# Filler matmuls on the tensor engine around the second group-norm statistics, between layer 0 and layer 1

A Trainium2 kernel in raw Bass, reviewed for correctness before it was run.

## The reference

~~~python
import numpy as np
import jax
import jax.numpy as jnp
def _softmax(x, axis=-1):
    return jax.nn.softmax(x, axis=axis)
def _gelu(x):
    return jax.nn.gelu(x, approximate=True)
def _silu(x):
    return jax.nn.silu(x)
def _sigmoid(x):
    return jax.nn.sigmoid(x)
def _layernorm(x, axis=-1, eps=1e-5):
    m = jnp.mean(x, axis=axis, keepdims=True)
    v = jnp.var(x, axis=axis, keepdims=True)
    return (x - m) / jnp.sqrt(v + eps)
def _scatter_add(tgt, idx, src, axis=0):
    return tgt.at[idx].add(src)
def _segment_sum(src, seg, n):
    return jax.ops.segment_sum(src, seg, n)
kernel_name = 'mk_conv_preact_d2_conv_nchw16_c7ac28'
def setup_inputs(seed: int = 0):
    np.random.seed(seed)
    _w = jnp.asarray
    def _rec_inputs():
        import jax
        import jax.numpy as jnp
        _gk = jax.random.key(seed)
        x = -0.000125 + 0.9999 * jax.random.normal(jax.random.fold_in(_gk, 1), (8, 16, 512, 512), jnp.float32)
        return x
    x = _rec_inputs()
    def _L0_conv_setup():
        import jax, jax.numpy as jnp
        import numpy as np
        from jax import lax
        K = 3
        P = 1
        _CONV_PAD = K - 1 - P
        def _rconv(a, w):
            return lax.conv_general_dilated(a, w, window_strides=(1, 1), padding=[(_CONV_PAD, _CONV_PAD), (_CONV_PAD, _CONV_PAD)], dimension_numbers=('NCHW', 'OIHW', 'NCHW'))
        key = jax.random.key(seed)
        k1, k2, k3, k4, k5 = jax.random.split(key, 5)
        N, C_IN, C_OUT, H, W = (8, 16, 16, 512, 512)
        x = jax.random.normal(k1, (N, C_IN, H, W), dtype=jnp.float32)
        scale = 1.0 / np.sqrt(C_IN * K * K)
        w_real = jax.random.normal(k2, (C_IN, C_OUT, K, K), dtype=jnp.float32) * scale
        w_imag = jax.random.normal(k3, (C_IN, C_OUT, K, K), dtype=jnp.float32) * scale
        b_real = jax.random.normal(k4, (C_OUT,), dtype=jnp.float32) * scale
        b_imag = jax.random.normal(k5, (C_OUT,), dtype=jnp.float32) * scale
        return {'x': x, 'w_real': w_real, 'w_imag': w_imag, 'b_real': b_real, 'b_imag': b_imag}
    _L0_conv_all = _L0_conv_setup()
    _L0_conv_in = {k: v for k, v in _L0_conv_all.items() if k in ('w_real', 'w_imag', 'b_real', 'b_imag', )}
    del _L0_conv_all
    def _L1_conv_setup():
        import jax, jax.numpy as jnp
        import numpy as np
        from jax import lax
        KERNEL_SIZE = 15
        def _mean_filter(x, k):
            B, C, H, W = x.shape
            pad = k // 2
            kh = jnp.ones((1, 1, k, 1), x.dtype) / k
            kw = jnp.ones((1, 1, 1, k), x.dtype) / k
            xr = x.reshape(B * C, 1, H, W)
            y = lax.conv_general_dilated(xr, kh, (1, 1), [(pad, pad), (0, 0)])
            y = lax.conv_general_dilated(y, kw, (1, 1), [(0, 0), (pad, pad)])
            return y.reshape(B, C, H, W)
        key = jax.random.key(seed)
        x = jax.random.normal(key, (8, 16, 512, 512), dtype=jnp.float32)
        return {'x': x}
    _L1_conv_all = _L1_conv_setup()
    _L1_conv_in = {k: v for k, v in _L1_conv_all.items() if k in ()}
    del _L1_conv_all
    return {
        "x": x,
        "L0_conv_w_real": _L0_conv_in["w_real"],
        "L0_conv_w_imag": _L0_conv_in["w_imag"],
        "L0_conv_b_real": _L0_conv_in["b_real"],
        "L0_conv_b_imag": _L0_conv_in["b_imag"],
    }
def reference(x, L0_conv_w_real, L0_conv_w_imag, L0_conv_b_real, L0_conv_b_imag):
    import jax
    import jax.numpy as jnp
    def _L0_conv_ref(x, w_real, w_imag, b_real, b_imag):
        import jax, jax.numpy as jnp
        import numpy as np
        from jax import lax
        K = 3
        P = 1
        _CONV_PAD = K - 1 - P
        def _rconv(a, w):
            return lax.conv_general_dilated(a, w, window_strides=(1, 1), padding=[(_CONV_PAD, _CONV_PAD), (_CONV_PAD, _CONV_PAD)], dimension_numbers=('NCHW', 'OIHW', 'NCHW'))
        X = jnp.fft.rfftn(x, axes=(-2, -1), norm='backward')
        Xr, Xi = (jnp.real(X), jnp.imag(X))
        wr = jnp.transpose(jnp.flip(w_real, axis=(-2, -1)), (1, 0, 2, 3))
        wi = jnp.transpose(jnp.flip(w_imag, axis=(-2, -1)), (1, 0, 2, 3))
        Yr = _rconv(Xr, wr) - _rconv(Xi, wi) + b_real[:, None, None]
        Yi = _rconv(Xr, wi) + _rconv(Xi, wr) + b_imag[:, None, None]
        Y = lax.complex(Yr, Yi)
        return jnp.fft.irfftn(Y, axes=(-2, -1), norm='backward')
    def _L1_conv_ref(x):
        import jax, jax.numpy as jnp
        import numpy as np
        from jax import lax
        KERNEL_SIZE = 15
        def _mean_filter(x, k):
            B, C, H, W = x.shape
            pad = k // 2
            kh = jnp.ones((1, 1, k, 1), x.dtype) / k
            kw = jnp.ones((1, 1, 1, k), x.dtype) / k
            xr = x.reshape(B * C, 1, H, W)
            y = lax.conv_general_dilated(xr, kh, (1, 1), [(pad, pad), (0, 0)])
            y = lax.conv_general_dilated(y, kw, (1, 1), [(0, 0), (pad, pad)])
            return y.reshape(B, C, H, W)
        return _mean_filter(x, KERNEL_SIZE)
    def _gn(v, G=8, eps=1e-5):
        B_, C_, H_, W_ = v.shape
        g = v.reshape(B_, G, C_ // G, H_, W_)
        m = jnp.mean(g, axis=(2, 3, 4), keepdims=True)
        s = jnp.var(g, axis=(2, 3, 4), keepdims=True)
        return ((g - m) / jnp.sqrt(s + eps)).reshape(v.shape)
    def _ln_c(v, eps=1e-6):
        m = jnp.mean(v, axis=1, keepdims=True)
        s = jnp.var(v, axis=1, keepdims=True)
        return (v - m) / jnp.sqrt(s + eps)
    def _ln_t(v, eps=1e-5):
        m = jnp.mean(v, axis=-1, keepdims=True)
        s = jnp.var(v, axis=-1, keepdims=True)
        return (v - m) / jnp.sqrt(s + eps)
    def _to_tokens(v):
        B_, C_, H_, W_ = v.shape
        return v.reshape(B_, C_, H_ * W_).transpose(0, 2, 1)
    def _from_tokens(t, like):
        B_, C_, H_, W_ = like.shape
        return t.transpose(0, 2, 1).reshape(B_, C_, H_, W_)
    x = x + _L0_conv_ref(_gn(x), L0_conv_w_real, L0_conv_w_imag, L0_conv_b_real, L0_conv_b_imag)
    x = x + _L1_conv_ref(_gn(x))
    return x
_drawn_inputs = setup_inputs
def setup_inputs(seed=0):
    import zlib
    import numpy as np
    out = dict(_drawn_inputs(seed))
    spreads = {}
    factors = {'L0_conv_b_real': 200.0, 'L0_conv_b_imag': 200.0}
    for name, (base, spread) in spreads.items():
        noise = np.random.default_rng([zlib.crc32(name.encode()), seed]).standard_normal(out[name].shape)
        drawn = base * np.exp(spread * noise) if base else spread * noise
        out[name] = jnp.asarray(drawn.astype(out[name].dtype))
    for name, factor in factors.items():
        out[name] = (out[name] * factor).astype(out[name].dtype)
    return out
~~~

## The kernel before

This version passed the check below.

Parts that the change does not touch are left out, as marked.

~~~python
import itertools
from contextlib import ExitStack
import numpy as np
import concourse.bass as bass
from concourse import mybir
F32 = mybir.dt.float32
F16 = mybir.dt.float16
ALU = mybir.AluOpType
ACT = mybir.ActivationFunctionType
P = 128
B, C, H, W = 8, 16, 512, 512
HB = P // C
HL = HB // 2
HP = P // 2
T = H // HB
GROUP = 2 * HB
HALF = W // 2
NZ = 5
HZ = HALF + 8
K = 15
R = K // 2
EPS = 1e-5
CHUNK = 4
NCH = T // CHUNK
CASTS = [("vector", 0), ("gpsimd", 4), ("vector", 1), ("gpsimd", 5), ("vector", 2), ("vector", 3)]
SCRATCH = 16
NDIFF = T - 1
NTURN = 4
COPIES = 5
LAG = 16
NQ = W // P
BAND = P + 2 * R
BOX_SCALE = 16.0
PRIMED = 1
ROW_SCALE = 32.0
MAT_SCALE = 2048.0
TAB_SCALE = 65536.0
NS = 3
USES = [len(range(s, T // 2, NS)) for s in range(NS)]
NU = 3 * C
NV = P
QUARTER = HALF // 4
NG = 8
RB = 4
GROUP_T = 4
REC = 12 * HP + P
WRAP_SCALE = 4096.0
LOWER = [("base", 0), ("base", 1), ("cosine", 0), ("cosine", 1), ("cosine", 2),
         ("base", 2), ("wrap", 3), ("sine", 0), ("sine", 1), ("sine", 2)]
UPPER = [("base", 0), ("base", 1), ("sine", 0), ("sine", 1), ("sine", 2),
         ("base", 2), ("cosine", 0), ("cosine", 1), ("cosine", 2), ("wrap", 3)]
TABLES = ["ident", "prev", "next_", "group_mean", "cosw",
          "to_virtual", "from_virtual", "stack_virtual", "low_rows", "c_mask", "trig_h", "trig_swapped", "virt_h",
          "hilbert_kernel", "hl_mask", "ends", "no_row", "hilbert32", "wrap_h16", "ident16", "hl_mask16", "hb_mask16", "band16", "hilbert16"]
IN_DRAM = ("hilbert_kernel", "wrap_h16", "no_row")
def tables():
# ... lines 57 to 104 left out
    out = {
        "ident": eye, "prev": prev, "next_": nxt,
        "group_mean": (c[:, None] // 2 == c[None, :] // 2) / GROUP,
        "hilbert16": split(hil * TAB_SCALE)[..., 0:HALF], "hilbert32": hil,
        "cosw": np.broadcast_to(np.cos(th * wsep), (P, *wsep.shape)),
        "to_virtual": tov, "from_virtual": fromv,
        "ident16": eye, "band16": box,
        "stack_virtual": stackv.reshape(NV, P), "wrap_h16": wrap.reshape(T, P, P),
        "low_rows": np.repeat([low for _, low, _ in kinds], C)[:, None],
# ... lines 114 to 120 left out
        "hilbert_kernel": np.tile(kern(np.arange(W)), (P, 1)),
# ... lines 122 to 124 left out
def build(nc, x, w_real, w_imag, b_real, b_imag, tab, bd_dram, out):
    x_v = x.rearrange("b c (s hl t) w -> b s c hl (t w)", s=2, hl=HL)
    out_v = out.rearrange("b c (s hl t) w -> b s c hl (t w)", s=2, hl=HL)
    with ExitStack() as ctx:
        def sb(name, shape, dt=F32):
            return ctx.enter_context(nc.sbuf_tensor(name, shape, dt))
        def sem(name):
            return ctx.enter_context(nc.semaphore(name))
        img = sb("img", [P, T, W])
        tb = {n: sb(n, list(tab[n].shape), tab[n].dtype) for n in TABLES if n not in IN_DRAM}
        vmat = sb("vmat", [NV, 12, NV], F16)
        cosw, sinw = tb["cosw"][:, :, QUARTER:], tb["cosw"][:, :, 0:HALF]
        arena = sb("arena", [P, 16 * W])
        piece = [arena[:, i * W:(i + 1) * W] for i in range(16)]
# ... lines 139 to 156 left out
        STAGED = 12 * HP
        GROUPS = T // GROUP_T
        BY_VECTOR = [g for g in range(2, GROUPS) if g % 2 == 1 or g == 2]
        STORES = [len(range(s, GROUPS, len(stage))) for s in range(len(stage))]
# ... lines 161 to 188 left out
        h_odd = ctx.enter_context(nc.psum_tensor("h_odd", [P, W], F32))
        h_ps = ctx.enter_context(nc.psum_tensor("h_ps", [P, 2, W], F32))
        p0_own = [ctx.enter_context(nc.psum_tensor(f"p0_{i}", [P, W], F32)) for i in range(3)]
        p0 = [p0_own[0][:], h_ps[:, 1], p0_own[1][:], p0_own[2][:]]
        p1 = ctx.enter_context(nc.psum_tensor("p1", [P, W], F32))
        p2 = ctx.enter_context(nc.psum_tensor("p2", [P, W], F32))
# ... lines 195 to 270 left out
        def row_sum(engine, link, scr, out_, j):
            def part(f):
                return base[:, f, j].unsqueeze(1).broadcast_to([P, T, C])
            def trig(f):
                return tb["trig_swapped" if j % 2 else "trig_h"][:, f].unsqueeze(2).broadcast_to([P, T, C])
            link(engine.tensor_tensor(scr, part(1), trig(0), ALU.mult))
            link(engine.tensor_tensor(out_, scr, part(0), ALU.add))
# ... lines 278 to 281 left out
        def _(sp):
# ... lines 283 to 292 left out
            for n in TABLES:
                if n not in IN_DRAM:
                    sp.dma_start(tb[n][:], tab[n]).then_inc(tab_in, 16)
            def load(b, k):
                for i in range(2):
# ... lines 298 to 322 left out
                if g == 2:
                    sp.wait_ge(vmat_in, 96)
                    sp.wait_ge(setup_done, 1)
                    for t in range(T - LAG, T - LAG + CHUNK, 2):
                        load_pair(0, t)
                if g in BY_VECTOR:
                    sp.wait_ge(bd_made, BY_VECTOR.index(g) + 1)
                else:
                    sp.wait_ge(bd_made_act, g + 1 - len([v for v in BY_VECTOR if v < g]))
                sp.dma_start(bd_dram[g * GROUP_T:(g + 1) * GROUP_T, :, 0:STAGED].rearrange("t p r -> p t r"),
                             stage[g % 3][:, 0:GROUP_T * STAGED].rearrange("p (t r) -> p t r", t=GROUP_T)
                             ).then_inc(bd_stored[g % 3], 16)
            for s in range(len(stage)):
                sp.wait_ge(bd_stored[s], 16 * STORES[s])
            sp.wait_ge(wrap_stored, 16)
            sp.dma_start(tail, tab["hilbert_kernel"]).then_inc(bias_in, 16)
            def matrices(b):
                def fetch(t, s):
                    sp.dma_start(bd_all[:, s], bd_dram[t]).then_inc(bd_in[s], 16)
                def turn(t, s, first):
                    sp.wait_ge(g_split, b * T + t + (PRIMED + 1))
                    sp.sem_inc(split_seen, 1)
                    if first * NG + s >= 2:
                        sp.wait_ge(h_made, b * T + t + (PRIMED - 1))
                        sp.sem_inc(slot_seen, 1)
                    for i in range(2):
                        sp.dma_start_transpose(xT[s % 2][:, :, (1 - i) * HP:(2 - i) * HP],
                                               gp_flat[s][i * HP:(i + 1) * HP]).then_inc(xt_in[s % 2], 16)
                sp.wait_ge(uv_summed, PRIMED + (b + 1) * NCH)
                for t in range(RB):
                    fetch(t, t)
                for t in range(NG):
                    turn(t, t, 0)
                    if t > RB:
                        sp.wait_ge(p0_ready, b * T + (PRIMED + t - RB))
                        fetch(t - 1, (t - 1) % RB)
                with sp.Fori(1, T // NG) as i:
                    for s in range(NG):
                        turn(i * NG + s, s, 1)
                        sp.wait_ge(p0_ready, b * T + i * NG + (PRIMED + s - RB))
                        fetch(i * NG + s - 1, (s - 1) % RB)
                sp.wait_ge(p0_ready, (b + 1) * T + (PRIMED - RB))
                fetch(T - 1, (T - 1) % RB)
            def rows_before(b):
                def shifted(first, rows, signal):
                    to, at = across_all[:, first * W:(first + rows) * W], T - R + first
                    of = img[:, at:at + rows, :].rearrange("p t w -> p (t w)")
                    for hl in range(HL - 1):
                        sp.dma_start(to[hl + 1:P:HL], of[hl:P:HL]).then_inc(signal, 16)
                    sp.dma_start(to[HP:P:HL], of[HL - 1:HP:HL]).then_inc(signal, 16)
                sp.wait_ge(p0_ready, (b + 1) * T + PRIMED)
                sp.dma_start(across_all[0:HP:HL], tab["no_row"]).then_inc(before_in[0], 16)
                sp.wait_ge(x1_whole, (b + 1) * T - 3)
                shifted(0, 4, before_in[0])
                sp.wait_ge(x1_whole, (b + 1) * T)
                shifted(4, 3, before_in[1])
            def rows_after(b, part):
                first, rows = ((0, CHUNK), (CHUNK, R - CHUNK))[part]
                to = across_all[:, first * W:(first + rows) * W]
                of = img[:, first:first + rows, :].rearrange("p t w -> p (t w)")
                sp.wait_ge(turned, b * T + first + rows + 1)
                for hl in range(HL - 1):
                    sp.dma_start(to[hl:P:HL], of[hl + 1:P:HL]).then_inc(after_in[part], 16)
                sp.dma_start(to[HL - 1:HP:HL], of[HP:P:HL]).then_inc(after_in[part], 16)
                sp.dma_start(to[HP + HL - 1:P:HL], tab["no_row"][:, 0:rows * W]).then_inc(after_in[part], 16)
            with sp.Fori(0, B - 1) as b:
                matrices(b)
                rows_before(b)
                for j in range(T // 2):
                    if j == T // 2 - 2:
                        sp.wait_ge(loaded_pair[LAG // 2 - 1], b * 32 + 64)
                        sp.sem_inc(stores_held, 1)
                    store(b, j, j % NS)
                    if j in (0, 2):
                        rows_after(b, j // 2)
                    if j == 4:
                        sp.wait_ge(turned, b * T + 1)
                        sp.dma_start(tail, tab["hilbert_kernel"]).then_inc(bias_in, 16)
            matrices(B - 1)
            rows_before(B - 1)
            for j in range(T // 2):
                store(B - 1, j, j % NS)
                if j in (0, 2):
                    rows_after(B - 1, j // 2)
            for s in range(NS):
                sp.wait_ge(stored[s], PRIMED + 32 * B * USES[s])
        @block.tensor
        def _(pe):
            mm = nc.tensor.matmul
            pe.wait_ge(tab_in, 16 * len(tb))
            def group_mean(n):
                pe.wait_ge(s_mean, n)
                mm(c_ps[:, 16:17], tb["group_mean"][:], sc[:, 0:1], start=True, stop=True).then_inc(s_gmean, 1)
            def group_variance(n):
                pe.wait_ge(s_dev, n)
                mm(c_ps[:, 17:18], tb["group_mean"][:], sc[:, 3:4], start=True, stop=True).then_inc(s_gvar, 1)
            def virtual_scales(b):
                pe.wait_ge(s_scale, b * 2 + 1)
                mm(c_ps[0:NV, 18:20], tb["to_virtual"][:], sc[:, 8:10], start=True, stop=True).then_inc(s_vsum, 1)
            def input_statistics(b):
                pe.wait_ge(uv_kept, b + 1)
                for k in range(4):
                    m = mm(uvT_ps[:, k, :], uv32[:, k * P:(k + 1) * P], tb["ident"][:], start=True, stop=True)
                m.then_inc(vxt_made, 1)
                group_mean(b * 2 + 1)
                pe.wait_ge(vxt_kept, b + 1)
                for a in range(2):
                    if a == 1:
                        group_variance(b * 2 + 1)
                    for half in range(2):
                        k = 2 * (1 - a) + half
                        m = mm(h_ps[0:NV, a, 0:HALF + NZ], uvT[:, k, :], tb["hilbert32"][:, k, :],
                               start=(half == 0), stop=(half == 1))
                m.then_inc(vh_made, 1)
                virtual_scales(b)
            def hilbert(dst, row, cols):
                for a in range(2):
                    for half in range(2):
                        k = 2 * (1 - a) + half
                        for i, (lx, lt) in enumerate(((0, 0), (0, 1), (1, 0))):
                            m = mm(dst(a), row[:, 4 * lx + k, :],
                                   tb["hilbert16"][:, lt, k, 0:cols],
                                   start=(half == 0 and i == 0), stop=(half == 1 and i == 2))
                return m
            def product(dst, mat, j, parts, start, stop):
                for i, (lm, lp) in enumerate(((0, 0), (0, 1), (1, 0))):
                    m = mm(dst, mat(6 * lm + j), parts(lp), start=start and i == 0, stop=stop and i == 2)
                return m
            def edge_terms(mat, rows):
                def add(c0, c1, j, z, first, last):
                    for i, (lm, lp) in enumerate(((0, 0), (0, 1), (1, 0))):
                        m = mm(c_ps[0:rows, c0:c1], mat(6 * lm + j), z(lp), start=first and i == 0,
                               stop=last and i == 2, skip_group_check=True)
                    return m
                def opp(f):
                    return lambda l: hv[l][0:rows, :, HALF + f:HALF + f + 2].rearrange("p a f -> p f a")
                def same(f):
                    return lambda l: hv[l][0:rows, ::-1, HALF + f:HALF + f + 1]
                add(0, 4, 3, opp(0), True, False)
                add(2, 6, 5, opp(2), False, False)
                add(2, 4, 2, same(2), False, False)
                return add(2, 4, 4, same(4), False, True)
            def sum_part(b, q, part):
                k, r = q * 2 // CHUNK, q * 2 % CHUNK
                if part == 0:
                    wait_rows(pe, b, 2 * q)
                    if r == 0:
                        pe.wait_ge(uvw_ready, b * NCH + k + 1)
                cols = slice(part * HALF, (part + 1) * HALF)
                for i in range(2):
                    w = uvw[k % 2][:, 4 * (r + i):4 * (r + i) + 4, :].rearrange("p j c -> p (j c)")
                    m = mm(uv_ps[i * HP:(i + 1) * HP, cols], w, img[:, 2 * q + i, cols],
                           start=(q == 0 and part == 0), stop=(q == T // 2 - 1 and part == 1),
                           skip_group_check=True)
                if r == CHUNK - 2 and part == 1:
                    m.then_inc(uv_summed, 1)
            def sum_rows(b, k):
                for q in range(k * CHUNK // 2, (k + 1) * CHUNK // 2):
                    for part in range(2):
                        sum_part(b, q, part)
            def front_hilbert(b, i, s, first):
                n = b * T + i * NG + s
                pe.wait_ge(xt_in[s % 2], 32 * (b * (T // 2) + i * (NG // 2) + s // 2 + 1))
                if first * NG + s >= 1:
                    pe.wait_ge(h_split, PRIMED + n - 1)
                hilbert(lambda a: hrow_ps[s % 2][:, a * HALF:(a + 1) * HALF], xT[s % 2], HALF).then_inc(h_made, 1)
            def layer0(b):
                def vm(j):
                    return vmat[:, j, :]
                pe.wait_ge(vg_split, b + 1)
                pe.wait_ge(vh_split, b + 1)
                for pt, jg, jh in ((p1[:], 2, 3), (p2[:], 4, 5), (p0[0], 0, 1)):
                    product(pt[0:NV, :], vm, jg, lambda l: gp[3][0:NV, l, :], True, False)
                    product(pt[0:NV, :], vm, jh, lambda l: hv[l][:, :, 0:HALF], False, True)
                pe.wait_ge(vz_split, b + 1)
                edge_terms(vm, NV).then_inc(v_mixed, 1)
                pe.wait_ge(kappa_made, b + 1)
                for i in range(3):
                    for f in range(3):
                        m = mm(c_tab[:, i], block_mat[:, 3 * i + f, :], kappa[:, f], start=(f == 0), stop=(f == 2))
                m.then_inc(c_made, 1)
                front_hilbert(b, 0, 0, 0)
                pe.wait_ge(v_rows, b + 1)
                mm(p0[2], tb["stack_virtual"][:], vrow[0:NV, :, :], start=True, stop=True).then_inc(v_stacked, 1)
                def front(i, s, first):
                    if first * NG + s + 1 < T:
                        front_hilbert(b, i + (s + 1) // NG, (s + 1) % NG, first + (s + 1) // NG)
                def operands(s):
                    def half_terms(bank, j, i3, half, opens, closes):
                        lm, lp = ((0, 0), (0, 1), (1, 0))[i3]
                        rows = slice(half * HP, (half + 1) * HP)
                        for own in (True, False):
                            out_half = half if own else 1 - half
                            part = gp[s][rows, lp, :] if own else hp[s % RB][rows, lp]
                            m = mm(bank[out_half * HP:(out_half + 1) * HP, :],
                                   bd[s % RB][rows, 6 * lm + (j if own else j + 1), :], part,
                                   start=opens and i3 == 0, stop=closes and i3 == 2, skip_group_check=True)
                        return m
                    def wrap_terms(half, closes):
                        for out_half in (half, 1 - half):
                            m = mm(p0[s % RB][out_half * HP:(out_half + 1) * HP, :],
                                   wrap_mat[s % RB][half * HP:(half + 1) * HP, out_half * HP:(out_half + 1) * HP],
                                   wrap_row[half * HP:(half + 1) * HP, :], start=False, stop=closes,
                                   skip_group_check=True)
                        return m
                    return half_terms, wrap_terms
                def late_base(s, steps):
                    half_terms, wrap_terms = operands(s)
                    for i3 in steps:
                        if i3 < 3:
                            half_terms(p0[s % RB], 0, i3, 1, False, False)
                        else:
                            wrap_terms(1, True).then_inc(p0_ready, 1)
                def mix(i, s, first):
                    n = b * T + i * NG + s
                    half_terms, wrap_terms = operands(s)
                    def lower(r):
                        kind, i3 = LOWER[r]
                        if kind == "base":
                            half_terms(p0[s % RB], 0, i3, 0, True, False)
                        elif kind == "wrap":
                            if first == 0 and s == 0:
                                pe.wait_ge(v_wrap, b + 1)
                                pe.sem_inc(mix_step, 1)
                            wrap_terms(0, False).then_inc(p0_half, 1)
                        elif kind == "cosine":
                            m = half_terms(p1[:], 2, i3, 0, True, False)
                            if i3 == 2:
                                m.then_inc(p1_half, 1)
                        else:
                            m = half_terms(p2[:], 4, i3, 0, False, True)
                            if i3 == 2:
                                m.then_inc(p2_ready, 1)
                    def upper(r):
                        kind, i3 = UPPER[r]
                        if kind == "base" or kind == "wrap":
                            if first * NG + s > 0:
                                late_base((s - 1) % NG, (i3,))
                        elif kind == "sine":
                            m = half_terms(p2[:], 4, i3, 1, True, False)
                            if i3 == 2:
                                m.then_inc(p2_half, 1)
                        else:
                            m = half_terms(p1[:], 2, i3, 1, False, True)
                            if i3 == 2:
                                m.then_inc(p1_ready, 1)
                    pe.wait_ge(bd_in[s % RB], 16 * (b * (T // RB) + i * (NG // RB) + s // RB + 1))
                    pe.wait_ge(h_split, PRIMED + n + 1)
                    if first * NG + s >= RB:
                        pe.wait_ge(x1_done, PRIMED + n - (RB - 1))
                    if first * NG + s > 0:
                        pe.wait_ge(p0_half, n)
                    pe.sem_inc(mix_step, 1)
                    for r in range(10):
                        if r == min(LOWER.index(("cosine", 0)), UPPER.index(("sine", 0))):
                            pe.wait_ge(t1_done, PRIMED + n)
                            pe.wait_ge(t2_done, PRIMED + n)
                            pe.sem_inc(mix_step, 1)
                        if r == UPPER.index(("cosine", 0)):
                            pe.wait_ge(p1_half, n + 1)
                            pe.sem_inc(mix_step, 1)
                        if r == LOWER.index(("sine", 0)):
                            pe.wait_ge(p2_half, n + 1)
                            pe.sem_inc(mix_step, 1)
                        lower(r)
                        upper(r)
                front(0, 0, 0)
                mix(0, 0, 0)
                for s in range(1, NG):
                    front(0, s, 0)
                    if s == 1:
                        pe.wait_ge(c_kept, b + 1)
                        pe.wait_ge(v_means, b + 1)
                        for j in range(3):
                            m = mm(c_ps[:, 40 + 2 * j:42 + 2 * j], tb["from_virtual"][:, j, :], vmean[:],
                                   start=True, stop=True)
                        m.then_inc(v_meant, 1)
                    if s == RB - 1:
                        pe.wait_ge(known_made, b + 1)
                    mix(0, s, 0)
                with pe.Fori(1, T // NG - 1) as i:
                    for s in range(NG):
                        front(i, s, 1)
                        mix(i, s, 1)
                for s in range(NG):
                    front(T // NG - 1, s, T // NG - 1)
                    mix(T // NG - 1, s, T // NG - 1)
                pe.wait_ge(p0_half, (b + 1) * T)
                pe.sem_inc(mix_step, 1)
                late_base(NG - 1, range(4))
                group_mean(b * 2 + 2)
                group_variance(b * 2 + 2)
            def layer1(b, follow):
                def turn_first():
                    for k in range(NQ):
                        cols = slice(k * P, (k + 1) * P)
                        mm(turned_ps[0][:, k, :], head[:, cols], tb["ident"][:], start=True, stop=False)
                        m = mm(turned_ps[0][:, k, :], tail[:, cols], tb["prev"][:], start=False, stop=True)
                    m.then_inc(turned, 1)
                def turn_step(u):
                    if u >= NTURN:
                        pe.wait_ge(low_done, b * T + u - (NTURN - 1))
                    pe.wait_ge(scaled_row, b * NDIFF + u)
                    for k in range(NQ):
                        m = nc.tensor.transpose(turned_ps[u % NTURN][:, k, :], diff_row(u)[:, k * P:(k + 1) * P],
                                                tb["ident"][:])
                    m.then_inc(turned, 1)
                def box_row(u):
                    pe.wait_ge(low_done, b * T + u + 1)
                    pe.wait_ge(row_out, PRIMED + b * T + u)
                    for k in range(NQ):
                        lo, hi = max(k * P - R, 0), min(k * P + P + R, W)
                        for l in range(2):
                            m = mm(p0[0][:, lo:hi], parts[u % 3][:, l, k, :],
                                   tb["band16"][:, lo - k * P + R:hi - k * P + R],
                                   start=(u == 0 and k == 0 and l == 0),
                                   stop=(u == T - 1 and k == NQ - 1 and l == 1), skip_group_check=True)
                    m.then_inc(banded, 1)
                pe.wait_ge(head_ready, b + 1)
                pe.wait_ge(tail_ready, b + 1)
                turn_first()
                turn_step(1)
                for u in range(T):
                    if u + 2 < T:
                        turn_step(u + 2)
                    box_row(u)
                    if follow and u > LAG:
                        sum_part(b + 1, (u - LAG - 1) // 2, (u - LAG - 1) % 2)
                if follow:
                    sum_part(b + 1, (T - LAG) // 2 - 1, 1)
                    for k in range((T - LAG) // CHUNK, NCH):
                        sum_rows(b + 1, k)
                    input_statistics(b + 1)
            for k in range(NCH):
                if k == NCH - SCRATCH // CHUNK:
                    pe.wait_ge(setup_done, 1)
                    pe.wait_ge(vmat_in, 96)
                sum_rows(0, k)
            input_statistics(0)
            with pe.Fori(0, B - 1) as b:
                layer0(b)
                layer1(b, True)
            layer0(B - 1)
            layer1(B - 1, False)
        @block.scalar
        def _(act):
            def copy(out_, in_):
                return nc.scalar.activation(out_, in_, ACT.Identity)
            def deviation(n):
                act.wait_ge(s_var, n)
                nc.scalar.activation(sc[:, 5:6], sc[:, 4:5], ACT.Sqrt).then_inc(s_sd, 1)
            act.wait_ge(tab_in, 16 * len(tb))
            for k, (engine, j) in enumerate(CASTS):
                nth = len([e for e, _ in CASTS[:k] if e == engine])
                act.wait_ge(sums_made if engine == "vector" else sums_made_pool, nth + 1)
                copy(smat[:, :, j], (full if engine == "vector" else full_g)[nth % 2]).then_inc(casted, 1)
            act.wait_ge(casted, len(CASTS))
            act.wait_ge(matrices_made, 2)
            for g in range(GROUPS):
                if g in BY_VECTOR:
                    continue
                if g >= len(stage):
                    act.wait_ge(bd_stored[g % 3], 16 * (g // 3))
                spread = stage[g % 3][:, 0:GROUP_T * STAGED].rearrange("p (q h) -> p h q", h=HL)
                rows = smat[:, g * GROUP_T:(g + 1) * GROUP_T].rearrange("p t j o -> p (t j o)")
                for h in range(HL):
                    ins = nc.scalar.activation(spread[:, h], rows, ACT.Identity, scale=tb["hl_mask"][:, h:h + 1])
                ins.then_inc(bd_made_act, 1)
            act.wait_ge(setup_done, 1)
            def virtual_input(b):
                act.wait_ge(uv_summed, PRIMED + (b + 1) * NCH)
                nc.scalar.activation(halves(uv32), parity(uv_ps[:]), ACT.Identity).then_inc(uv_kept, 1)
                act.wait_ge(vxt_made, b + 1)
                copy(uvT, uvT_ps).then_inc(vxt_kept, 1)
            act.wait_ge(bd_made, len(BY_VECTOR))
            act.wait_ge(bd_made_act, GROUPS - len(BY_VECTOR))
            def image(b, follow):
                virtual_input(b)
                deviation(b * 2 + 1)
                act.wait_ge(s_scale, b * 2 + 1)
                act.wait_ge(row_out, PRIMED + b * T)
                def normalise(i, s, first=1):
                    n = b * T + i * NG + s
# ... lines 706 to 827 left out
        def _(dve):
            V = nc.vector
            count = [0]
            def link(ins, s=setup_chain):
                count[0] += 1
                ins.then_inc(s, 1)
                dve.wait_ge(s, count[0])
            dve.sem_inc(uv_summed, PRIMED)
            V.memset(sc[:, 0:24], 0.0)
# ... lines 837 to 840 left out
            dve.wait_ge(zeroed, 2)
            dve.wait_ge(tab_in, 16 * len(tb))
            dve.wait_ge(w_in, 16 * (2 * (2 + 3) + 2))
            V.tensor_reduce(sc[:, 0:1], flat[:, 0:2 * 144], mybir.AxisListType.X, ALU.max,
# ... lines 845 to 849 left out
            link(V.tensor_scalar(flat[:, 0:4 * 144], flat[:, 0:4 * 144], sc[:, 3:4], MAT_SCALE, ALU.mult, ALU.mult))
            link(V.tensor_scalar(tb["cosw"][:], tb["cosw"][:], unscale, None, ALU.mult))
            link(V.tensor_scalar(sc[:, 26:27], sc[:, 3:4], MAT_SCALE * ROW_SCALE / WRAP_SCALE, None, ALU.mult))
            link(V.tensor_tensor(sc[:, 27:28], sc[:, 26:27], tb["low_rows"][:], ALU.mult))
            wr, wi = raw
            link(V.tensor_copy(aa[:, 0, 0], wr[:, :, 1]))
# ... lines 856 to 893 left out
            def spread_rows(g):
# ... lines 895 to 897 left out
                V.tensor_tensor(stage[g % 3][:, 0:GROUP_T * STAGED].rearrange("p (q c h) -> p q c h", c=C, h=HL),
                                smat[:, rows].rearrange("p t j o -> p (t j) o").unsqueeze(3)
                                .broadcast_to([P, 12 * GROUP_T, C, HL]),
                                tb["hl_mask16"][:].unsqueeze(1).unsqueeze(1).broadcast_to([P, 12 * GROUP_T, C, HL]),
                                ALU.mult).then_inc(bd_made, 1)
            link(V.tensor_scalar(bcol[:, 1:2], bcol[:, 1:2], -1.0, None, ALU.mult))
# ... lines 904 to 906 left out
            for i, j in enumerate((3, 5, 0)):
                for f in range(3):
                    link(V.tensor_tensor(block_mat[:, 3 * i + f, :].rearrange("p (s c h) -> p s c h", s=2, h=HL),
                                         base[:, f, j].unsqueeze(1).unsqueeze(3).broadcast_to([P, 2, C, HL]),
                                         tb["hb_mask16"][:].rearrange("p (s c h) -> p s c h", s=2, h=HL), ALU.mult))
            for primed in (t1_done, t2_done, first_added, q_done, x1_done, g_split, h_made, h_split, p0_ready,
                           row_out, *stored):
# ... lines 914 to 924 left out
            def statistics(n, b, of_input):
# ... lines 926 to 951 left out
                V.tensor_scalar(sc[:, 17:18], sc[:, 8:9], -BOX_SCALE / ROW_SCALE, None, ALU.mult)
                V.tensor_scalar(edge_bias[:], tb["ends"][:], sc[:, 9:10], BOX_SCALE / ROW_SCALE, ALU.mult, ALU.mult)
                V.tensor_scalar(sc[:, 23:24], sc[:, 9:10], R * BOX_SCALE / ROW_SCALE, None, ALU.mult)
                V.tensor_scalar(sc[:, 18:19], sc[:, 9:10], (R + 1) * BOX_SCALE / ROW_SCALE, None,
                                ALU.mult).then_inc(s_scale, 1)
            FIRST_LINKS = 10
            LINKS = 24
            def scales(b, i):
# ... lines 960 to 975 left out
                for f in range(2):
                    ins = V.tensor_tensor(kappa[:, 1 + f], kappa[:, 0],
                                          tb["trig_h"][:, f].unsqueeze(2).broadcast_to([P, T, 2]), ALU.mult)
                ins.then_inc(kappa_made, 1)
                dve.wait_ge(vg_done, b + 1)
# ... lines 981 to 992 left out
            def layer0(b):
# ... lines 994 to 1007 left out
                V.tensor_scalar(edge[0:NV, 6:8], edge[0:NV, 2:4], unscale[0:NV], None, ALU.mult).then_inc(edge_kept, 1)
                for dst, pt, cc, wave in ((t1, p1, 4, cosw), (t2, p2, 0, sinw)):
                    for a in range(2):
                        ins = V.scalar_tensor_tensor(dst[0:NV, a, :], pt[0:NV, a * HALF:(a + 1) * HALF],
# ... lines 1012 to 1034 left out
                def known_means():
# ... lines 1036 to 1038 left out
                    for f in range(2):
                        for a in range(2):
                            ins = V.scalar_tensor_tensor(known[:, :, a], tb["trig_h"][:, f], vwrap[:, 1 + f, a:a + 1],
                                                         known[:, :, a], ALU.mult, ALU.add)
                        lk(ins)
# ... lines 1044 to 1048 left out
                def wave_terms(n, t, s, first):
# ... lines 1050 to 1059 left out
                    for a in range(2):
                        ins = V.scalar_tensor_tensor(t2[:, a, :], p2[:, a * HALF:(a + 1) * HALF],
                                                     bias_c[:, 0, t, 1 - a:2 - a], sinw[:, a, :],
                                                     ALU.add, ALU.mult)
# ... lines 1064 to 1150 left out
        def _(pool):
            G = nc.gpsimd
            pool.wait_ge(max_w, 1)
            G.partition_all_reduce(sc[:, 1:2], sc[:, 0:1], P, bass.bass_isa.ReduceOp.max).then_inc(max_all, 1)
            pool.wait_ge(tab_in, 16 * len(tb))
            def sum_weights(b, k):
                pool.wait_ge(uv_summed, PRIMED + b * NCH + max(k - 1, 0))
                rows = tb["virt_h"][:, k * CHUNK:(k + 1) * CHUNK, :].rearrange("p t j -> p (t j)")
                G.tensor_tensor(uvw[k % 2], rows.unsqueeze(2).broadcast_to([P, 16, C]),
                                tb["c_mask"][:].unsqueeze(1).broadcast_to([P, 16, C]),
                                ALU.mult).then_inc(uvw_ready, 1)
            pool.wait_ge(base_ready, 1)
# ... lines 1163 to 1256 left out
_INS = ["x", "L0_conv_w_real", "L0_conv_w_imag", "L0_conv_b_real", "L0_conv_b_imag"]
def kernel(**inputs):
# ... lines 1259 to 1262 left out
    for name in _INS:
        a = np.ascontiguousarray(inputs[name])
        arrays[f"in_{name}"] = a
        args.append(nc.dram_tensor(f"in_{name}", a.shape, mybir.dt.from_np(a.dtype), kind="ExternalInput").ap())
    tab = {}
    for name, a in tables().items():
        arrays[f"tab_{name}"] = a
        tab[name] = nc.dram_tensor(f"tab_{name}", a.shape, mybir.dt.from_np(a.dtype), kind="ExternalInput").ap()
    bd_dram = nc.dram_tensor("bd_dram", (T, P, REC), F16, kind="Internal").ap()
    out = nc.dram_tensor("out_0", (B, C, H, W), F32, kind="ExternalOutput").ap()
# ... lines 1273 to 1276 left out
~~~

## The change

Between the last mixed row of layer 0 and the first turned row of layer 1, the tensor engine has only two tiny statistics matmuls to issue, so it sits idle and its clock falls back to half rate. The change adds `keep_warm(count)`, which issues full-width fp16 matmuls from resident tables (`ident16`, `hilbert16`) into the bank `p2`, whose contents layer 0 no longer needs. Twelve go before `group_mean` and eight after `group_variance`, so layer 1 starts with the array at full clock. The results are discarded.

~~~diff
--- before.py
+++ after.py
@@ -409,8 +409,12 @@
         @block.tensor
         def _(pe):
             mm = nc.tensor.matmul
             pe.wait_ge(tab_in, 16 * len(tb))
+            def keep_warm(count):
+                for _ in range(count):
+                    mm(p2[:], tb["ident16"][:], tb["hilbert16"][:, 0, 0:2, :].rearrange("p k n -> p (k n)"),
+                       start=True, stop=True)
             def group_mean(n):
                 pe.wait_ge(s_mean, n)
                 mm(c_ps[:, 16:17], tb["group_mean"][:], sc[:, 0:1], start=True, stop=True).then_inc(s_gmean, 1)
             def group_variance(n):
@@ -609,10 +613,12 @@
                     mix(T // NG - 1, s, T // NG - 1)
                 pe.wait_ge(p0_half, (b + 1) * T)
                 pe.sem_inc(mix_step, 1)
                 late_base(NG - 1, range(4))
+                keep_warm(12)
                 group_mean(b * 2 + 2)
                 group_variance(b * 2 + 2)
+                keep_warm(8)
             def layer1(b, follow):
                 def turn_first():
                     for k in range(NQ):
                         cols = slice(k * P, (k + 1) * P)
~~~

## The check

The check is the build for the chip, then a run in the instruction-level simulator with its race detector on. The run must end, and the outputs must be finite and agree with the reference within bounds. The ways it can end:

A. it passes
B. a data race: two accesses to the same memory (SBUF, PSUM or DRAM) that nothing orders, a PSUM bank conflict among them
C. a semaphore race: a wait that different increments can meet, or an increment or clear that is not ordered with a wait and can change what the wait sees
D. deadlock or hang: instructions wait on each other for ever, whether the build finds the cycle, the simulator stops, or the run times out
E. NaN or inf turns up in an output or on the way
F. wrong values: finite, but they differ from the reference by more than the check allows
G. a read of memory that was never written or still holds another tile's data, or an access out of bounds
H. the build refuses the kernel: no space, an operand or instruction that the hardware rules do not allow, or a check of the builder such as low-precision accumulation
I. the chip stops the program with an error

## The review, before the run

The motive is sound. The Trainium skill's page "TensorE: Matmul & The Clock Gate" says an idle window of about 3.4 µs drops the array to half clock. The risk lies in the destination, since every filler matmul overwrites the whole bank `p2` with `start=True`.

**Operands.** `ident16` and `hilbert16` are not in `IN_DRAM`, so both are in SBUF, and the PE has waited `tab_in, 16 * len(tb)`. `hilbert` indexes `tb["hilbert16"][:, lt, k, 0:cols]` with `cols = HALF`. The slice `[:, 0, 0:2, :]` is therefore 2 × 256 = 512 contiguous fp16 columns. The output is 512 fp32 columns, exactly one bank. No shape, dtype or bank-size problem is visible, and the shown code never writes these tables after load.

**Semaphores.** `keep_warm` neither increments nor waits, so every count stays as it was. The fillers only delay the matmuls behind them (`group_mean` for the twelve, layer 1 for the eight), and no cycle can form.

**`keep_warm(8)`, after `group_variance`.** `group_variance` waits on `s_dev` at `b * 2 + 2`, the statistics of the finished layer-0 image. Those need the last x1 row, which needs the last `t2`, so all reads of `p2` are finished. If `turned_ps` or `uv_ps` aliases `p2`, its next writer is the PE itself, in program order. Safe.

**`keep_warm(12)`, before `group_mean`.** The last real writer of `p2` is `mix` for row n = (b+1)·T − 1. Its `("sine", 2)` step closes the bank with `m.then_inc(p2_ready, 1)`. The reader is the vector engine in `wave_terms`: `V.scalar_tensor_tensor(t2[:, a, :], p2[:, a * HALF:(a + 1) * HALF], ...)`, once for each half. The signal that frees the bank is `t2_done`.

The PE takes that signal only inside the next row's `mix`: `pe.wait_ge(t2_done, PRIMED + n)`. With T = 64 and b = 0, row 63 waits for 1 + 63 = 64, which covers rows 0 to 62. The read of row 63 raises `t2_done` to 65, and nothing on the PE waits for 65 before the fillers.

After row 63 the PE executes:
- `pe.wait_ge(p0_half, (b + 1) * T)`, a semaphore the PE itself increments;
- `late_base(NG - 1, range(4))`, eight matmuls into `p0[3]` with no wait;
- `keep_warm(12)`, writing all of `p2`.

The waits on `x1_done` cover only row n − 4 and earlier. `h_split` and `bd_in` concern inputs. No path runs from the vector engine's last read of `p2` back to the first filler.

Before the change this gap did no harm. The PE's next write to `p2` came after `group_mean`, whose `s_mean` wait sits behind that read.

The timing margin is also thin. Eight 512-column matmuls take about 1.7 µs warm. The vector engine runs on the order of four PSUM-source operations of 256 columns for t1 and t2, near 0.4 µs each, and may already be behind. A late read would take table values in place of the sine sum. The PSUM page of the Trainium skill says that a TensorE write and a VectorE access to one bank and quadrant at once is a collision. A race detector needs only the missing order, and it is missing for every image.

**Other banks.** `c_ps` appears to share a bank with `p0[3]`, judging by the `known_made` wait at `s == RB - 1`. The fillers do not touch it. `p1` and the other `p0` banks are untouched too.

**Numerics.** Filler values are finite table entries, so they would not produce NaN. If the race resolved badly, x1 would be wrong in the last row of each image, but the race is reported first.

**Least trusted place:** `keep_warm(12)` directly after `late_base(NG - 1, range(4))`. It lacks a wait for `t2_done` to reach `PRIMED + (b + 1) * T`.

Chances: A 5%, B 90%, C 1%, D 1%, E 0.5%, F 1.5%, G 0.5%, H 0.5%, I 0%.

Forecast: B

## The result

The version failed with a data race.

~~~text
PsumBankConflict: PSUM bank conflict (core 0): DVE READ(p2) and the earlier PE WRITE(p2) both use PSUM bank 7, partitions 0-31, and nothing orders them: the earlier instruction is PE instruction #3522 and engine DVE is only synchronized with PE instructions through #3500. Two engines may not access one 2048-byte PSUM bank within the same 32-partition quadrant at the same time, reads included and whether or not their bytes overlap (here partitions 0-127 on PE and 0-127 on DVE): the bank is one single-ported RAM per partition and the hardware does not arbitrate. On trn2 the NEFF runs to completion and NRT reports TRAINIUM_NC_ERROR_TYPE_PSUM_COLLISION (NRT_EXEC_COMPLETED_WITH_ERR, code 1004), a colliding read can return corrupted data and a colliding Activation or DVE write is mostly dropped; measured for every pairing of a PE write, an Activation read or write and a DVE read or write in one block, clean across quadrants and across banks. Order the two with a semaphore wait, or put them on different banks. (neuron-cc's scheduler fences such pairs, in a pass concourse does not run; Tile serializes the accesses to each PSUM bank.)
Prior Instruction I-3217 :  PE Matmult out=[dt.float32@p2_set:[[512, 128], [1, 512]]] in=[dt.float16@hilbert16_set:[[2048, 128], [1, 512]], dt.float16@ident16_set:[[128, 128], [1, 128]]] start_tensor_calc=True stop_tensor_calc=True tile_size=(128, 128) tile_position=(0, 0) 
Current Instruction I-11504 : DVE TensorScalarPtr wait:S[p2_ready]>=R[DVE_tmp_11483] out=[dt.float32@ob_all_set+1536:[[3072, 128], [1, 256]]] in=[dt.float32@p2_set:[[512, 128], [1, 256]], dt.float32@bias_c_set+127:[[256, 128], [1, 1]], dt.float32@cosw_set:[[640, 128], [1, 256]]] op0=AluOpType.add reverse0=False op1=AluOpType.mult reverse1=False apply_transpose=False is_tensor_scalar_addr=False is_scalar_tensor_tensor=True is_tensor_tensor_scan=False negate_second_output=False 
~~~

## The repair

A later version passed the same check. Against the failing version:

~~~diff
--- before.py
+++ after.py
@@ -406,19 +406,19 @@
                     rows_after(B - 1, j // 2)
             for s in range(NS):
                 sp.wait_ge(stored[s], PRIMED + 32 * B * USES[s])
         @block.tensor
         def _(pe):
             mm = nc.tensor.matmul
             pe.wait_ge(tab_in, 16 * len(tb))
             def keep_warm(count):
                 for _ in range(count):
-                    mm(p2[:], tb["ident16"][:], tb["hilbert16"][:, 0, 0:2, :].rearrange("p k n -> p (k n)"),
+                    mm(h_odd[:], tb["ident16"][:], tb["hilbert16"][:, 0, 0:2, :].rearrange("p k n -> p (k n)"),
                        start=True, stop=True)
             def group_mean(n):
                 pe.wait_ge(s_mean, n)
                 mm(c_ps[:, 16:17], tb["group_mean"][:], sc[:, 0:1], start=True, stop=True).then_inc(s_gmean, 1)
             def group_variance(n):
                 pe.wait_ge(s_dev, n)
                 mm(c_ps[:, 17:18], tb["group_mean"][:], sc[:, 3:4], start=True, stop=True).then_inc(s_gvar, 1)
             def virtual_scales(b):
                 pe.wait_ge(s_scale, b * 2 + 1)
~~~

## Why

**The fault.** `keep_warm` writes its results into a bank that the vector engine may still be reading:

`mm(p2[:], tb["ident16"][:], ...)`

The call `keep_warm(12)` stands directly after `late_base(NG - 1, range(4))` and before `group_mean(b * 2 + 2)`. At that point the tensor engine has not yet learned that the last row's sine sum has left `p2`.

**Which read.** The DVE instruction reads `p2` columns 0 to 255, with `bias_c` at offset 127 in a partition row of 256. The code indexes it as `bias_c[:, 0, t, 1 - a:2 - a]`. With T = 64 and a last dimension of 2, 2·63 + 1 = 127, so t = 63 and a = 0. This is the first half of `t2` for the last row.

**Which write.** Counting only matmuls, image 0 gives:
- `sum_rows`: 16 × 8 = 128
- `input_statistics`: 11
- virtual products: 18
- edge terms: 12
- `c_tab`: 9
- stacked row and `from_virtual`: 1 + 3
- `front_hilbert`: 64 × 12 = 768
- mix steps, the last `late_base` included: 64 × 40 = 2560

The total is 3510, so the twelve fillers are #3511 to #3522. The tool's #3522 is the twelfth filler of image 0.

Ten matmuls lie between the last sine matmul and the fillers: two wrap terms of row 62, then eight in the final `late_base`. The last sine matmul is therefore #3500, the one that carries `p2_ready`. The message says that DVE is synchronized through exactly that number.

**Order of events.**
- The tensor engine issues #3500 and raises `p2_ready`.
- It issues #3501 and #3502, passes `pe.wait_ge(p0_half, (b + 1) * T)`, a count it raises itself, then issues #3503 to #3510, without any wait on the vector engine.
- It issues the fillers.
- The DVE read of row 63, which the tool lists after the filler, waits only for `p2_ready`.

The return signal is `t2_done`. The last wait on it is row 63's `pe.wait_ge(t2_done, PRIMED + n)`, for 64, which covers rows 0 to 62. Row 63's own read would raise it to 65, and nothing on the tensor engine waits for that before the fillers.

The earlier kernel had the same missing wait without harm. Its next write to `p2` came after `group_mean`, whose `s_mean` wait needs the finished image.

**The repair.** Its one changed line sends the fillers to `h_odd` instead of `p2`. By its name, and by the `hrow_ps[s % 2]` double buffering, `h_odd` holds the Hilbert rows of odd index; the definition of `hrow_ps` is left out.

Row 63 is the last odd row. Before its mix the tensor engine executes `pe.wait_ge(h_split, PRIMED + n + 1)`, that is 65 for image 0, which says that the split of row 63 has been read out. That wait precedes every filler in program order. On that reading the bank is free, so the repair orders the accesses and does not merely quiet the checker. The later version passed.

`keep_warm(8)` uses the same helper and so moves to `h_odd` as well. In `p2` it was already safe, because it follows the waits of `group_mean` and `group_variance`. The semaphores, the filler counts and the input operands are unchanged.

**Not settled.** The run stopped at the first conflict, so later images were not reached; the code there is the same. Waiting for `t2_done` to reach `PRIMED + (b + 1) * T` before `keep_warm(12)`, with `p2` kept, should also order the pair (not run), but it would delay the fillers. No run shows whether the fillers keep the clock up.

## On a chip

Yes, it can fail there. The Trainium skill's page "PSUM — Partial Sum Buffer" says that a TensorE write and a VectorE read in one bank and quadrant at once raise `PSUM_COLLISION`: the run completes with status 1004, and the read can return wrong data. By the code, a read that comes after a filler, with no collision at all, would take table values in place of row 63's sine sum; how often either happens depends on timing, and nothing shown was run on a chip.

## The review in hindsight

The forecast was right in letter and place. The step that decided it was counting the return signal to its last value: the review did not assume that row 63 is covered; it computed that row 63's wait of 64 covers rows 0 to 62, that the read raises `t2_done` to 65, and that nothing on the tensor engine waits for 65 before the fillers. It then checked other waits on the path (`p0_half`, `x1_done`, `h_split`, `bd_in`) and judged the two calls separately, clearing `keep_warm(8)` through the statistics waits.

One consequence was stated too narrowly. The review says that, if the race resolved badly, "x1 would be wrong in the last row of each image". The second group norm takes its mean and variance over all of x1, so wrong values there could also shift the normalisation of every row in the affected groups.

## What to carry to other kernels

When filler work with discarded results is added, treat its destination as a real write: find the last access to that bank by each other engine, under every tensor name that shares it, and the wait by which the writing engine learns that this access has finished. In a loop where the wait for step n sits in step n + 1, the last step has no such wait, so check whether code placed after the loop supplies one before it writes the bank, or uses a bank whose last access is already covered. Count the semaphore at its final value, and check each call site of a helper separately, since one may be ordered and another not.
